# A change to a kernel

A Trainium2 kernel in raw Bass. Each change is traced through the code before it is run; then its result is given, and at the end why.

## The inputs

From the reference program:

~~~python
kernel_name = 'mk_adaln_ffn_d2_seqx_r8_0a114b'
~~~

The reference program's inputs, by name, type and shape:

~~~text
x: float32 [32, 32, 256]
cond_2048: float32 [32, 256]
L0_cond_b: float32 [256]
L0_ffn_attn_norm_w: float32 [256]
L0_ffn_q_w: float32 [2048, 256]
L0_ffn_k_w: float32 [512, 256]
L0_ffn_v_w: float32 [512, 256]
L0_ffn_o_w: float32 [256, 2048]
L0_ffn_q_norm_w: float32 [128]
L0_ffn_k_norm_w: float32 [128]
L0_ffn_ffn_norm_w: float32 [256]
L0_ffn_gate_w: float32 [8, 256]
L0_ffn_wg: float32 [8, 176, 256]
L0_ffn_wu: float32 [8, 176, 256]
L0_ffn_wd: float32 [8, 256, 176]
L1_cond_ada_w: float32 [256, 1536]
L1_cond_ada_b: float32 [1536]
L1_cond_qkv_w: float32 [256, 6144]
L1_cond_qkv_b: float32 [6144]
L1_cond_out_w: float32 [2048, 256]
L1_cond_out_b: float32 [256]
L1_cond_ffn_w1: float32 [256, 1024]
L1_cond_ffn_b1: float32 [1024]
L1_cond_ffn_w2: float32 [1024, 256]
L1_cond_ffn_b2: float32 [256]
L1_ffn_A: float32 [8, 64, 256]
L1_ffn_B: float32 [8, 256, 64]
L1_ffn_Wr: float32 [8, 256]
L1_ffn_br: float32 [8]
~~~

## The kernel

This version passes the check below. Parts that the changes do not touch are left out, as marked.

~~~python
from contextlib import ExitStack
import numpy as np
import concourse.bass as bass
from concourse import mybir
ALU = mybir.AluOpType
ACT = mybir.ActivationFunctionType
F32 = mybir.dt.float32
U32 = mybir.dt.uint32
F32R = mybir.dt.float32r
AX_X = mybir.AxisListType.X
P = 128
D = 256
DH = 128
DK = D // P
BATCH, SEQ = 32, 32
TOK = BATCH * SEQ
TILES = TOK // P
BT = P // SEQ
HQ, HKV = 16, 4
REP = HQ // HKV
BANK = 512
CHUNKS = TOK // BANK
CB = BANK // SEQ
CT = BANK // P
QKV0 = 2 * HKV * DH + HQ * DH
NPROJ = QKV0 // BANK
NE, INTER = 8, 176
EI = NE * INTER
MI = EI // P
GROUPS = HQ // 4
MLP = 4 * D
MM = MLP // P
# ... lines 33 to 39 left out
RAWS = 4
STREAM = 3 * D
SS = 3
# ... lines 43 to 55 left out
def build_program(nc, x_tok, x_T, cond_T, cols, consts, rope_w, w_qkv0, w_o0, w_gate0, w_moe, w_ada,
                  w_attn1, w_ffn1, w_lora, w_r, out):
    with ExitStack() as ctx:
        def sb(name, shape, dt=F32):
            return ctx.enter_context(nc.sbuf_tensor(name, shape, dt))
        def sem(name):
            return ctx.enter_context(nc.semaphore(name))
# ... lines 63 to 69 left out
        xT = sb("xT", [P, DK, TOK])
        yT = sb("yT", [P, DK, TOK])
        act_hi = sb("act_hi", [P, DK, TOK], F32R)
        act_lo = sb("act_lo", [P, DK, TOK], F32R)
        hid = sb("hid", [P, TILES, D])
# ... lines 75 to 80 left out
        raw_s = sb("raw_s", [P, SS * STREAM])
# ... lines 82 to 89 left out
        stat = sb("stat", [P, 48])
# ... lines 91 to 97 left out
        rt = sb("rt", [P, 10, TILES, NE])
        ridx = sb("ridx", [P, TILES, 8], U32)
        bst = sb("bst", [P, TILES, 8])
        ps = ctx.enter_context(nc.psum_tensor("ps", [P, 8, BANK], F32))
        comb_dram = nc.dram_tensor("comb_dram", [2, NE, TOK], F32, kind="Internal").ap()
        def c_(name, k=0, n=1):
            return col[:, COLS[name][0] + k:COLS[name][0] + k + n]
        def k_(name):
            return cst[:, CONSTS[name][0]:CONSTS[name][1]]
        ident = k_("ident")
        raw_p = raw_w[:].rearrange("p (s n) -> p s n", s=RAWS)
# ... lines 109 to 115 stand in the diff
        def carve(sizes):
            at, found = 0, []
# ... lines 118 to 133 left out
        raw_, qr, kn, r2, qkT, v0_ = carve([NR * BANK, NQK, BANK, BANK, NQK, 2 * BANK])
        raw = raw_.rearrange("p (r n) -> p r n", r=NR)
# ... lines 136 to 142 stand in the diff
        cb = cb_.rearrange("p (r n) -> p r n", r=3)
        qT1, kT1 = carve([4 * BANK, 4 * BANK])
# ... lines 145 to 160 left out
        down_hi, down_lo = (w[:, 10:12, :].rearrange("p a b -> p (a b)")[:, 0:SS * D].rearrange("p (r n) -> p r n", r=SS)
# ... lines 162 to 164 left out
        def f32(ap):
            return ap.bitcast(F32)
        def batches(ap, n):
            return ap.rearrange("p (b l) -> p b l", b=n)
        def over(ap, n):
            return ap.unsqueeze(len(ap.shape)).broadcast_to([*ap.shape, n])
# ... lines 171 to 178 left out
        ld_piece = [sem(f"ld_piece{i}") for i in range(RAWS)]
        ld_late = [sem(f"ld_late{i}") for i in range(NPROJ - RAWS)]
        ld_ada = sem("ld_ada")
        ld_small = sem("ld_small")
        ld_xtok = sem("ld_xtok")
        ld_o0 = sem("ld_o0")
        ld_slice = [sem(f"ld_slice{i}") for i in range(SS)]
        st_comb = sem("st_comb")
        ld_cb = [sem(f"ld_cb{i}") for i in range(SS)]
        ld_cb1 = [sem(f"ld_cb1_{i}") for i in range(CHUNKS * MR)]
        ld_tail = sem("ld_tail")
        stored = sem("stored")
        s_out1 = sem("out1")
        s_proj1 = sem("proj1")
        s_piece_lo = sem("piece_lo")
        s_o0_head = sem("o0_head")
        s_combT_ready = sem("combT_ready")
        s_hm_ready = sem("hm_ready")
        s_hm_used = sem("hm_used")
        s_slice_lo = sem("slice_lo")
        s_hmk_used = sem("hmk_used")
        s_selT_ready = sem("selT_ready")
        s_y_ready = sem("y_ready")
# ... lines 202 to 207 stand in the diff
        s_roped = sem("roped")
        s_nrm_ready = sem("nrm_ready")
        s_ada_mm = sem("ada_mm")
        s_bd_zero = sem("bd_zero")
        s_frstd = sem("frstd")
# ... lines 213 to 223 left out
        s_proj0 = sem("proj0")
# ... lines 225 to 233 left out
        s_hid_attn = sem("hid_attn")
        s_gsh = sem("gsh")
        s_gexp = sem("gexp")
        s_combT_psum = sem("combT_psum")
# ... lines 238 to 240 left out
        s_moe_u = sem("moe_u")
# ... lines 242 to 271 left out
        s_hnT = sem("hnT")
        s_h2_f32 = sem("h2_f32")
        s_h2_ready = sem("h2_ready")
        s_hn_ready = sem("hn_ready")
        s_glog = sem("glog")
        s_comb = sem("comb")
# ... lines 278 to 294 left out
        QK = NPROJ - 1
        ORDER = (QK - 1, *range(QK - 1), QK)
        QK_BANK = (2, 3, 0, 1, 2)
        Y_FIRST, Y_REST = slice(0, 2), slice(2, TILES)
        U = GROUPS * CHUNKS
        NP1 = 4 * GROUPS
        NM = CHUNKS * MI
# ... lines 302 to 309 stand in the diff
               + [(m, c) for c in range(CHUNKS) for m in range(MM - SS, MM)])
        LORA = [(m, c) for c in range(CHUNKS) for m in (0, 3, 1, 2)]
        def parts_of(n, f):
            if MI <= n < MI + MM:
# ... lines 314 to 316 left out
        def conv_out(q, b, tiles):
            c, s = divmod(q, PAIR)
            rows = slice(SEQ * b, SEQ * (b + 1))
            src = ps[SEQ * q:SEQ * (q + 1), 4:8, :].rearrange("p e (i t b) -> p e i t b", i=SEQ // 2, b=BT)
# ... lines 321 to 330 left out
        def _(sp):
            sp.dma_start(col[:], cols).then_inc(ld_cols, 16)
            sp.dma_start(cst[:], consts).then_inc(ld_consts, 16)
            sp.dma_start(xT[:], x_T).then_inc(ld_x, 16)
            for i in range(NPROJ):
                sp.dma_start(raw0(i), w_qkv0[ORDER[i]]).then_inc(ld_piece[i] if i < RAWS else ld_late[i - RAWS], 16)
# ... lines 337 to 340 left out
            sp.dma_start(cond[:], cond_T).then_inc(ld_ada, 16)
            sp.dma_start(wada, w_ada).then_inc(ld_ada, 16)
# ... lines 343 to 356 stand in the diff
                while at < P:
                    e = (lo + at) // width
                    n = min(P - at, (e + 1) * width - lo - at)
                    parts.append((e, at, n))
                    at += n
                if len(parts) == 1:
                    e, at, n = parts[0]
# ... lines 364 to 384 stand in the diff
            sp.dma_start(raw_t[:, 1, 2 * D:3 * D], w_lora[MR - 1, :, D:2 * D]).then_inc(ld_tail, 16)
            for i in range(8, NP1):
                sp.wait_ge(s_piece_lo, NPROJ + i - RAWS + 1)
                sp.dma_start(raw_p[:, i % RAWS, :], w_attn1[i]).then_inc(ld_piece[i % RAWS], 16)
            for f in range(SS, MM + MR - 1):
                sp.wait_ge(s_slice_lo, MI + f - SS + 1)
                src = w_ffn1[f] if f < MM else w_lora[f - MM]
                sp.dma_start(raw_t[:, f % SS, 0:2 * D], src).then_inc(ld_slice[f % SS], 16)
            for c in range(CHUNKS):
# ... lines 394 to 400 stand in the diff
            for t in range(TILES):
# ... lines 402 to 405 left out
        def _(pool):
            G = nc.gpsimd
            done = [0]
            def link(ins):
                done[0] += 1
                ins.then_inc(s_pool_chain, 1)
                pool.wait_ge(s_pool_chain, done[0])
            def inv_root(dst, src, n, scale, eps, done_sem):
                link(G.tensor_scalar(dst, src, scale, eps, ALU.mult, ALU.add))
                G.tensor_tensor(dst, dst, half[:, 0:n], ALU.pow).then_inc(done_sem, 1)
            def piece_lo(i, raw, slot):
                pool.wait_ge(s_piece_hi, i + 1)
                G.tensor_tensor(flat(w_lo[:, slot]), raw, flat(f32(w_hi[:, slot])),
                                ALU.subtract).then_inc(s_piece_lo, 1)
            def slice_lo(n, f, parts, last=True):
                pool.wait_ge(s_slice_hi, n + 1)
                hi, lo = parts_of(n, f)
                ins = G.tensor_tensor(flat(lo[:, 0:parts, :]), raw_t[:, f % SS, 0:parts * P],
                                      flat(f32(hi[:, 0:parts, :])), ALU.subtract)
                if last:
                    ins.then_inc(s_slice_lo, 1)
# ... lines 427 to 430 left out
            def stats0(t):
                pool.wait_ge(s_squares, (4 * QK + 1) * t + 1)
# ... lines 433 to 435 left out
                for a, n in ((0, HKV), (HKV, HQ)):
                    pool.wait_ge(s_squares, (4 * QK + 1) * t + 1 + HKV if a == 0 else (4 * QK + 1) * (t + 1))
                    if t >= 2:
                        pool.wait_ge(s_s0_taken, t - 1)
                        pool.wait_ge(s_roped, QK * (t - 1))
                    dst = nrt[:, t % 2, a:a + n]
                    link(G.tensor_scalar(dst, ssq[:, t % 2, a:a + n], r, r, ALU.mult, ALU.mult))
                    link(G.tensor_scalar(dst, dst, 1.0 / DH, 1e-6, ALU.mult, ALU.add))
# ... lines 444 to 467 stand in the diff
                                f32(act_hi[:, :, t * P:(t + 1) * P]), ALU.subtract).then_inc(done_sem, 1)
            for c in range(CHUNKS):
                for t in range(c * CT, (c + 1) * CT + 2):
                    if t < (c + 1) * CT:
                        pool.wait_ge(s_lnst, t + 1)
                        inv_root(stat[:, 32 + t:33 + t], bst[:, t, 7:8], 1, 1.0, 1e-6, s_lrstd)
# ... lines 474 to 492 left out
            pool.wait_ge(s_slice_hi, MI + MM + 2)
            G.tensor_tensor(flat(strm_lo[:, MM % SS, 2:4, :]), raw_t[:, 0, 2 * D:3 * D],
                            flat(f32(strm_hi[:, MM % SS, 2:4, :])), ALU.subtract).then_inc(s_slice_lo, 1)
# ... lines 496 to 498 left out
        def _(act):
            A = nc.scalar.activation
            squares = [0]
            def square(src, n, total):
                if squares[0] >= 3:
                    act.wait_ge(s_squares, squares[0] - 2)
                A(junk[:, squares[0] % 3, 0:n], src, ACT.Square, accum_out=total).then_inc(s_squares, 1)
                squares[0] += 1
            def piece_hi(i, raw_slot, slot):
                act.wait_ge(ld_piece[raw_slot], 16 * ((i - NPROJ) // RAWS + 2))
                A(flat(w_hi[:, slot]), raw_p[:, raw_slot, :], ACT.Copy).then_inc(s_piece_hi, 1)
            def slice_hi(n, f, parts, last=True):
                uses = f // SS + 1 if n < MI else (MI - 1 - f % SS) // SS + 1 + f // SS + 1
                act.wait_ge(ld_slice[f % SS], 16 * uses)
# ... lines 513 to 521 stand in the diff
                act.dma_start(shifts[SEQ * g:SEQ * (g + 1), :], flat_w(g, run)).then_inc(ld_shifts, 16)
# ... lines 523 to 526 left out
            def piece0_hi(i):
                act.wait_ge(ld_piece[i] if i < RAWS else ld_late[i - RAWS], 16)
                A(flat(w_hi[:, i]), raw0(i), ACT.Copy).then_inc(s_piece_hi, 1)
            def take_conv(tiles):
                for q in range(PAIR):
                    for b in range(BT):
                        A(*conv_out(q, b, tiles), ACT.Copy).then_inc(s_y_act, 1)
            def take_y(t):
                act.wait_ge(s_ytok_T, t + 1)
                for m in range(DK):
                    A(act_hi[:, m, t * P:(t + 1) * P], ps[:, Y_BANK, m * P:(m + 1) * P], ACT.Copy,
                      scale=c_("anw", m)).then_inc(s_yhi, 1)
            def square_y(t):
                square(hid[:, t, :], D, stat[:, t:t + 1])
            def exp0(t):
                act.wait_ge(s_s0_shifted, t + 1)
                A(sm_e[:], sm_s[:], ACT.Exp).then_inc(s_e0, 1)
            def take_proj(t, k):
                n = NPROJ * t + k
                act.wait_ge(s_proj0, n + 1)
                src = ps[:, k % 4, :]
                if k == NPROJ - 1:
# ... lines 549 to 551 left out
                    A(v0[:, t % 2, :], src, ACT.Copy, scale=stat[:, 8 + t:9 + t]).then_inc(s_v0_ready, 1)
# ... lines 553 to 555 left out
                if t >= 1:
                    act.wait_ge(s_roped, QK * (t - 1) + k if k else QK * t)
                A(raw[:, k, :], src, ACT.Copy).then_inc(s_raw_ready, 1)
# ... lines 559 to 563 left out
            def take_qkT(t):
                if t >= 1:
                    act.wait_ge(s_s0, t)
                for k in range(QK):
                    f = QK * t + k
                    act.wait_ge(s_qkT_in_psum, f + 1)
                    A(qkT[:, k * BANK:(k + 1) * BANK], ps[:, QK_BANK[k], :], ACT.Copy).then_inc(s_qkT_copied, 1)
                    if k == 3 and t + 1 < TILES:
# ... lines 572 to 577 stand in the diff
                for b in range(BT):
                    act.wait_ge(s_pv0, BT * t + b + 1)
                    A(attnT4[:, :, b, :], ps[:, 4 + b, :].rearrange("p (h q) -> p h q", h=HQ),
                      ACT.Copy).then_inc(s_pv0_copied, 1)
# ... lines 582 to 588 left out
            for i in range(3, NPROJ):
                piece0_hi(i)
            take_conv(Y_REST)
            for s in range(TILES + 1):
# ... lines 593 to 617 stand in the diff
                    act.wait_ge(s_hm_used, n - 1)
                A(hid_hi[:, n % 2, :], hm[:, n % 3, :], ACT.Copy).then_inc(s_hm_hi, 1)
            def gate(n):
                act.wait_ge(s_moe_g, n + 1)
# ... lines 622 to 643 stand in the diff
                act.wait_ge(s_zT, t + 1)
                src = ps[:, 6 + t % 2, 0:D].rearrange("p (m n) -> p m n", m=DK)
                A(xT[:, :, t * P:(t + 1) * P], src, ACT.Copy).then_inc(s_xT1_copied, 1)
            def mod_hi(n, t, src):
                act.wait_ge(s_mod, n + 1)
                A(act_hi[:, :, t * P:(t + 1) * P], src.rearrange("p (m n) -> p m n", m=DK),
                  ACT.Copy).then_inc(s_mod_hi, 1)
            def take_proj1(u):
                j = u // CHUNKS
                for k in range(12):
# ... lines 654 to 660 left out
                    src = ps[:, n % 2, :]
# ... lines 662 to 690 left out
            for u in range(U + 1):
# ... lines 692 to 701 left out
                if u < U:
                    for i in ((4 * j + 6, 4 * j + 7, 4 * j + 8) if u % CHUNKS == CHUNKS - 1 else (4 * j + 5,)):
                        if WSLOTS <= i < NP1:
                            used_sem, count = piece_free(i)
# ... lines 706 to 768 left out
        def _(dve):
            done = [0]
            V = nc.vector
            def link(ins):
                done[0] += 1
                ins.then_inc(s_dve_chain, 1)
                dve.wait_ge(s_dve_chain, done[0])
# ... lines 776 to 788 left out
            for r in range(4):
                i = slice(r * SEQ // 4, (r + 1) * SEQ // 4)
                n = DK * SEQ // 4
                src = shifts.rearrange("p (i m l) -> p i m l", i=SEQ, m=DK)[:, i].rearrange(every)[:, :, ::-1]
# ... lines 793 to 816 left out
            def rope(t):
                for k in range(QK):
                    m = QK * t + k
                    at = (k + 1) % QK
                    dve.wait_ge(s_raw_ready, QK * t + at + 1)
                    src = raw[:, at, :]
                    i = 0
                    if k == 0 and t >= 1:
                        dve.wait_ge(s_qkT_in_psum, QK * t)
                    if k == QK - 1:
                        dve.wait_ge(s_nrm_ready, 2 * t + 1)
                        link(V.tensor_tensor(kn.rearrange("p (h d) -> p h d", h=4), src.rearrange("p (h d) -> p h d", h=4),
                                             over(nrm[:, t % 2, 0:HKV], DH), ALU.mult))
                        src = kn
                        i = 2
                    s4 = src.rearrange("p (h d) -> p h d", h=4)
                    q4 = qr[:, k * BANK:(k + 1) * BANK].rearrange("p (h d) -> p h d", h=4)
                    r4 = r2.rearrange("p (h d) -> p h d", h=4)
                    halves = "p h (x d) -> p h x d"
                    V.tensor_tensor(q4, s4, rep(tables[:, i, :], 4), ALU.mult)
                    link(V.tensor_tensor(r4.rearrange(halves, x=2), s4.rearrange(halves, x=2)[:, :, ::-1, :],
                                         rep(tables[:, i + 1, :], 4).rearrange(halves, x=2), ALU.mult))
                    V.tensor_tensor(q4, q4, r4, ALU.add).then_inc(s_roped, 1)
                    dve.wait_ge(s_roped, m + 1)
# ... lines 841 to 845 left out
            def softmax0_tail(t):
                softmax_ratio(s_e0, t + 1)
                if t >= 1:
                    dve.wait_ge(s_pv0, BT * t)
                V.transpose(flat(pT[:]), flat(sm_e[:])).then_inc(s_bd0, 1)
            def softmax1_tail(u):
# ... lines 852 to 854 left out
                for b in range(BT):
                    rows = slice(SEQ * b, SEQ * (b + 1))
                    V.transpose(bd[rows, u % 2, :, b, :], sm_e[rows]).then_inc(s_bd1, 1)
            def softmax0_head(t):
                dve.wait_ge(s_nrm_ready, 2 * t + 2)
                dve.wait_ge(s_s0, t + 1)
                V.tensor_tensor(sm_s[:], ps[:, 4, :].rearrange("p (h k) -> p h k", h=HQ),
                                over(nrm[:, t % 2, HKV:HKV + HQ], SEQ), ALU.mult).then_inc(s_s0_taken, 1)
# ... lines 863 to 892 stand in the diff
                                    over(c_("adab", 0, NADA), BATCH), ALU.add).then_inc(s_ada_ready, 1)
# ... lines 894 to 913 stand in the diff
                    link(V.tensor_tensor(rt[:, 0, g], logits, rep(bias, g.stop - g.start), ALU.add))
                    src = rt[:, 0, g]
                link(V.tensor_reduce(bst[:, g, 0], src, AX_X, ALU.max))
                return V.tensor_tensor(rt[:, 1, g], src, over(bst[:, g, 0], NE), ALU.subtract)
            def probs(g=slice(0, TILES)):
                link(V.tensor_reduce(bst[:, g, 1], rt[:, 2, g], AX_X, ALU.add))
                link(V.reciprocal(bst[:, g, 2], bst[:, g, 1]))
                link(V.tensor_tensor(rt[:, 3, g], rt[:, 2, g], over(bst[:, g, 2], NE), ALU.mult))
                for t in range(g.start, g.stop):
                    ins = V.max(rt[:, 4, t, :], rt[:, 3, t, :])
                link(ins)
                for t in range(g.start, g.stop):
                    ins = V.max_index(ridx[:, t, :], rt[:, 4, t, :], rt[:, 3, t, :])
                link(ins)
# ... lines 928 to 950 stand in the diff
                                ALU.mult).then_inc(s_hm32, 1)
                dve.wait_ge(s_hm_hi, n + 1)
                V.tensor_tensor(hid_lo[:, n % 2, :], hm[:, n % 3, :], f32(hid_hi[:, n % 2, :]),
                                ALU.subtract).then_inc(s_hm_ready, 1)
            for n in range(NM):
                dve.wait_ge(s_sg_ready, n + 1)
                dve.wait_ge(s_moe_u, n + 1)
# ... lines 958 to 964 stand in the diff
            dve.wait_ge(ld_xtok, 16)
            def residual1(a):
                c = 2 * a // CT
                dve.wait_ge(s_hm_used, NM - CHUNKS * (CHUNKS - 1 - c))
                t2 = slice(2 * a, 2 * a + 2)
                link(V.tensor_tensor(hid[:, t2, :], ps[:, a, :].rearrange("p (b n) -> p b n", b=2), hid[:, t2, :], ALU.add))
                V.tensor_tensor(xres[:, t2, :], xres[:, t2, :], hid[:, t2, :], ALU.add).then_inc(s_x1_ready, 1)
            def ln_stats(src, t, done_sem):
                link(V.bn_stats(bst[:, t, 0:6], src))
                V.bn_aggr(bst[:, t, 6:8], bst[:, t, 0:6]).then_inc(done_sem, 1)
            def ln_apply(dst, src, t, r, done_sem):
                V.tensor_scalar(dst, src, bst[:, t, 6:7], stat[:, r + t:r + t + 1], ALU.subtract,
                                ALU.mult).then_inc(done_sem, 1)
            def modulate(src, n, t, dst, ring, scale, shift, done_sem):
# ... lines 979 to 985 left out
                V.tensor_tensor(m4, m4, over(ada[:, shift * DK:(shift + 1) * DK, b4], SEQ), ALU.add).then_inc(s_mod, 1)
# ... lines 987 to 1015 left out
            def add_out(u):
                j, c = divmod(u, CHUNKS)
                dve.wait_ge(s_out1, 4 * (u + 1))
                for m in range(DK):
                    dst, src = yT[:, m, c * BANK:(c + 1) * BANK], ps[:, 6 + m, :]
# ... lines 1021 to 1120 left out
        def _(pe):
# ... lines 1122 to 1159 left out
            def keep_warm(n, bank, at=0):
                for _ in range(n):
                    nc.tensor.transpose(ps[:, bank, at:at + P], ident, ident)
# ... lines 1163 to 1194 left out
            def scores0(t):
# ... lines 1196 to 1203 left out
                pe.wait_ge(s_qkT_copied, QK * (t + 1))
# ... lines 1205 to 1211 left out
            def pv0(t):
                pe.wait_ge(s_v0_ready, t + 1)
                pe.wait_ge(s_bd0, t + 1)
                if t >= 1:
                    pe.wait_ge(s_hid_attn, t)
                for j in range(HKV):
                    for b in range(BT):
                        rows = slice(SEQ * b, SEQ * (b + 1))
# ... lines 1220 to 1223 left out
                            last.then_inc(s_pv0, 1)
            TURNS = ((0,), (1, 2), (3,), ())
# ... lines 1226 to 1236 stand in the diff
                        turn_qk(t + 1, TURNS[h // REP])
                        if h // REP == 2 and t + 2 < TILES:
                            turn_y(t + 2)
                    if t + 1 < TILES and h == HQ - 3:
                        turn_qk(t + 1, (QK - 1,))
# ... lines 1242 to 1253 stand in the diff
                last.then_inc(s_glog, 1)
            turn_y(0)
            for s in range(TILES + 1):
                if s < TILES:
                    proj(s, range(NPROJ - 2 if s >= 1 else NPROJ))
                if s == 0:
# ... lines 1260 to 1263 left out
                            last = mm(ps[:, 4, n * BATCH:(n + 1) * BATCH], wada[:, m, n * P:(n + 1) * P], cond[:, m, :],
                                      start=(m == 0), stop=(m == DK - 1))
# ... lines 1266 to 1281 stand in the diff
                if s < TILES:
                    if s == 0:
                        turn_qk(0, range(QK - 1))
# ... lines 1285 to 1295 stand in the diff
            def moe_up(n):
                m, c = MOE[n]
# ... lines 1298 to 1332 stand in the diff
            def turn_z(t):
                pe.wait_ge(s_z_ready, t + 1)
# ... lines 1335 to 1337 left out
                for m in range(DK):
                    nc.tensor.transpose(ps[:, 4 + t % 2, m * P:(m + 1) * P], z[:, t % 2, m * P:(m + 1) * P], ident)
# ... lines 1340 to 1555 left out
        np.tile(causal, (BT, 1)), np.tile(np.arange(NE), (P, 1))], axis=1).astype(np.float32)
# ... lines 1557 to 1604 left out
~~~

## The check

Each version is built for the chip and then run in the instruction-level simulator with its race detector on. The run must end, and the outputs must be finite and agree with the reference within bounds. A version can fail by a data race, a semaphore race, a deadlock, NaN or inf, wrong values, a read of memory that it has not written, or a refusal by the build. The simulator fills memory that was never written with NaN and refuses most reads of bytes that still belong to an earlier tile. The race detector takes semaphore waits and drains, with what follows from them, as order. Queue order serves between TensorE's matmuls and transposes, except in the row-tile case below; on another engine it does not order a compute instruction's write after an earlier compute instruction's read, whatever the distance. It also counts as data races, when nothing orders them, two engines on one PSUM bank and 32-partition quadrant, reads included; two matmuls from different row tiles of one tiling mode into one bank and quadrant; and two Pool instructions in which different Q7 cores both read or both write the same 16 partitions, the cores being counted from each operand's start partition. A wait on an engine's compute instruction covers its earlier compute instructions. Most reads of SBUF or PSUM bytes last written under another tensor's name are refused, padding included.

## Change 1, to the kernel above

~~~diff
--- before.py
+++ after.py
@@ -109,7 +109,8 @@
         wo0 = raw_w[:].rearrange("p (h n) -> p h n", h=HQ)
         raw_t = raw_s[:].rearrange("p (s n) -> p s n", s=SS)
         raw_x = xres[:].rearrange("p t n -> p (t n)").rearrange("p (s n) -> p s n", s=NPROJ - RAWS)
-        attnT = raw_s[:, 0:4 * BANK]
+        attnT = xT[:].rearrange("p m n -> p (m n)")
+        hn = yT[:].rearrange("p m n -> p (m n)").rearrange("p (t n) -> p t n", t=TILES)
         attnT4 = attnT.rearrange("p (h b q) -> p h b q", h=HQ, b=BT)
         ropew = sm_e[:].rearrange("p h k -> p (h k)").rearrange("p (i d) -> p i d", i=4)
         wada = bd[:].rearrange("p r a b c -> p (r a b c)")[:, 0:DK * 6 * D].rearrange("p (m n) -> p m n", m=DK)
@@ -136,7 +137,6 @@
         v0 = v0_.rearrange("p (r n) -> p r n", r=2)
         h2_, cmbT, sg_, hu_, hm_, cb_ = carve([DK * TOK, TOK, 2 * BANK, 2 * BANK, 3 * BANK, 3 * TOK])
         h2 = h2_.rearrange("p (m n) -> p m n", m=DK)
-        hn = cb_[:, 0:3 * D].rearrange("p (r n) -> p r n", r=3)
         hu = hu_.rearrange("p (r n) -> p r n", r=2)
         sg = sg_.rearrange("p (r n) -> p r n", r=2)
         hm = hm_.rearrange("p (r n) -> p r n", r=3)
@@ -202,6 +202,10 @@
         s_pool_chain = sem("pool_chain")
         s_piece_hi = sem("piece_hi")
         s_slice_hi = sem("slice_hi")
+        s_down_hi = sem("down_hi")
+        s_down_lo = sem("down_lo")
+        s_hsq = sem("hsq")
+        s_h2_hi = sem("h2_hi")
         s_squares = sem("squares")
         s_yrstd = sem("yrstd")
         s_s0_taken = sem("s0_taken")
@@ -302,8 +306,16 @@
         NF = CHUNKS * MM
         NL = CHUNKS * MR
         HD = DH // 2
-        MOE = [(m, c) for m in range(MI - 2) for c in range(CHUNKS)] + [
-            (MI - 2, 0), (MI - 1, 0), (MI - 2, 1), (MI - 1, 1)]
+        MOE = ([(m, c) for c in range(CHUNKS) for m in range(SS)]
+               + [(m, c) for m in range(SS, MI - 2) for c in range(CHUNKS)]
+               + [(m, c) for c in range(CHUNKS) for m in range(MI - 2, MI)])
+        UNIT = {mc: n for n, mc in enumerate(MOE)}
+        EARLY = TILES - 1
+        PIECE_TURNS = (9, 11, 13, 15)
+        def up_turn(f):
+            return UNIT[f - SS, CHUNKS - 1] + 1
+        def down_turn(f):
+            return UNIT[f - SS, CHUNKS - 1] + 3
         Z_BEHIND = (4, 6, 8, 10)
         FFN = ([(m, c) for c in range(CHUNKS) for m in range(SS)]
                + [(m, c) for m in range(SS, MM - SS) for c in range(CHUNKS)]
@@ -343,14 +355,8 @@
             sp.wait_ge(s_piece_lo, NPROJ)
             sp.dma_start(wo0, w_o0).then_inc(ld_o0, 16)
             sp.dma_start(xres[:], x_tok).then_inc(ld_xtok, 16)
-            sp.wait_ge(s_o0_head, HQ * TILES)
             for f in range(SS):
                 sp.dma_start(raw_t[:, f, :], w_moe[f]).then_inc(ld_slice[f], 16)
-            for i in range(RAWS):
-                sp.dma_start(raw_p[:, i, :], w_attn1[i]).then_inc(ld_piece[i], 16)
-            sp.wait_ge(s_combT_ready, CHUNKS)
-            sp.dma_start(comb_dram[0], cmbT[0:NE, :]).then_inc(st_comb, 16)
-            sp.wait_ge(st_comb, 16)
             def spread(dst, layer, m, width, done_sem, s=slice(0, TOK)):
                 lo, at = m * P, 0
                 parts = []
@@ -364,21 +370,33 @@
                     parts = [(e, 0, n // 2), (e, n // 2, n - n // 2)]
                 for e, at, n in parts:
                     sp.dma_start(dst[at:at + n, :], comb_dram[layer, e:e + 1, s].broadcast_to([n, s.stop - s.start])).then_inc(done_sem, 16)
-            for m in range(MI):
-                if m >= SS:
-                    sp.wait_ge(s_hm_ready, CHUNKS * (m - SS + 1))
+            for c in range(CHUNKS):
+                for f in ((SS,), (SS + 1, SS + 2))[c]:
+                    sp.wait_ge(s_down_lo, f - SS + 1)
+                    sp.dma_start(raw_t[:, f % SS, :], w_moe[f]).then_inc(ld_slice[f % SS], 16)
+                s = slice(c * BANK, (c + 1) * BANK)
+                sp.wait_ge(s_combT_ready, c + 1)
+                sp.dma_start(comb_dram[0, :, s], cmbT[0:NE, s]).then_inc(st_comb, 16)
+                sp.wait_ge(st_comb, 16 * (c + 1))
+                for m in range(SS):
+                    spread(cb[:, m, s], 0, m, INTER, ld_cb[m], s)
+            sp.wait_ge(s_o0_head, HQ * TILES)
+            for i in range(RAWS):
+                sp.dma_start(raw_p[:, i, :], w_attn1[i]).then_inc(ld_piece[i], 16)
+            for m in range(SS, MI):
+                if m >= 2 * SS:
+                    sp.wait_ge(s_down_lo, m - SS + 1)
+                    sp.dma_start(raw_t[:, m % SS, :], w_moe[m]).then_inc(ld_slice[m % SS], 16)
+                sp.wait_ge(s_hm_ready, UNIT[m - SS, CHUNKS - 1] + 1)
                 spread(cb[:, m % SS, :], 0, m, INTER, ld_cb[m % SS])
-                if m >= SS:
-                    sp.wait_ge(s_slice_lo, m - SS + 1)
-                    sp.dma_start(raw_t[:, m % SS, :], w_moe[m]).then_inc(ld_slice[m % SS], 16)
-                if m in (6, 7):
-                    i = m - 2
+                if m in (8, 9):
+                    i = m - 4
                     sp.wait_ge(s_piece_lo, NPROJ + i - RAWS + 1)
                     sp.dma_start(raw_p[:, i % RAWS, :], w_attn1[i]).then_inc(ld_piece[i % RAWS], 16)
             for i in range(6, 8):
                 sp.wait_ge(s_piece_lo, NPROJ + i - RAWS + 1)
                 sp.dma_start(raw_p[:, i % RAWS, :], w_attn1[i]).then_inc(ld_piece[i % RAWS], 16)
-            sp.wait_ge(s_slice_lo, MI)
+            sp.wait_ge(s_down_lo, MI)
             for f in range(SS):
                 sp.dma_start(raw_t[:, f, 0:2 * D], w_ffn1[f]).then_inc(ld_slice[f], 16)
             sp.dma_start(raw_t[:, 0, 2 * D:3 * D], w_lora[MR - 1, :, 0:D]).then_inc(ld_tail, 16)
@@ -394,7 +412,7 @@
                 s = slice(c * BANK, (c + 1) * BANK)
                 sp.wait_ge(s_selT_ready, c + 1)
                 sp.dma_start(comb_dram[1, :, s], selT[0:NE, s]).then_inc(st_comb, 16)
-                sp.wait_ge(st_comb, 16 * (c + 2))
+                sp.wait_ge(st_comb, 16 * (CHUNKS + c + 1))
                 for n in range(c * MR, (c + 1) * MR):
                     m = LORA[n][0]
                     spread(cb1[:, m, s], 1, m, RANK, ld_cb1[n], s)
@@ -444,24 +462,48 @@
                     link(G.tensor_tensor(dst, dst, half[:, 0:n], ALU.pow))
                     G.tensor_scalar(nrm[:, t % 2, a:a + n], dst, r, 1.0 if a == 0 else DH ** -0.5,
                                     ALU.mult, ALU.mult).then_inc(s_nrm_ready, 1)
+            def rstd_h(t):
+                pool.wait_ge(s_hsq, t + 1)
+                inv_root(stat[:, 24 + t:25 + t], stat[:, 16 + t:17 + t], 1, 1.0 / D, 1e-6, s_frstd)
             for t in range(TILES):
                 stats0(t)
+                if t >= 2:
+                    rstd_h(t - 2)
                 if t == 0:
                     pool.wait_ge(s_ada_mm, 1)
                     G.memset(bd[:], 0.0).then_inc(s_bd_zero, 1)
-            for t, n in ((0, TILES - 1), (TILES - 1, 1)):
-                pool.wait_ge(s_squares, (4 * QK + 1) * TILES + t + n)
-                inv_root(stat[:, 24 + t:24 + t + n], stat[:, 16 + t:16 + t + n], n, 1.0 / D, 1e-6, s_frstd)
-            def moe_slice_lo(f):
-                slice_lo(f, f, 4, last=False)
+            def h2_lo(t):
+                s = slice(t * P, (t + 1) * P)
+                pool.wait_ge(s_h2_hi, t + 1)
+                G.tensor_tensor(act_lo[:, :, s], h2[:, :, s], f32(act_hi[:, :, s]),
+                                ALU.subtract).then_inc(s_h2_ready, 1)
+            def up_lo(f):
+                slice_lo(f, f, 4)
+            def down_part_lo(f):
+                pool.wait_ge(s_down_hi, f + 1)
                 G.tensor_tensor(down_lo[:, f % SS, :], raw_t[:, f % SS, 2 * D:3 * D], f32(down_hi[:, f % SS, :]),
-                                ALU.subtract).then_inc(s_slice_lo, 1)
-            for f in range(SS):
-                moe_slice_lo(f)
-            for f in range(SS, MI):
-                moe_slice_lo(f)
-                if f - SS < RAWS:
-                    piece_lo(NPROJ + f - SS, raw_p[:, (f - SS) % RAWS, :], f - SS)
+                                ALU.subtract).then_inc(s_down_lo, 1)
+            rstd_h(EARLY - 1)
+            h2_lo(0)
+            h2_lo(1)
+            up_lo(0)
+            down_part_lo(0)
+            for t in range(2, EARLY):
+                h2_lo(t)
+            for f in range(1, SS):
+                up_lo(f)
+                down_part_lo(f)
+            rstd_h(EARLY)
+            h2_lo(EARLY)
+            for n in range(NM):
+                for f in range(SS, MI):
+                    if n == up_turn(f):
+                        up_lo(f)
+                    if n == down_turn(f):
+                        down_part_lo(f)
+                if n in PIECE_TURNS:
+                    i = PIECE_TURNS.index(n)
+                    piece_lo(NPROJ + i, raw_p[:, i % RAWS, :], i)
             def mod_lo(n, t, src, done_sem):
                 pool.wait_ge(s_mod_hi, n + 1)
                 G.tensor_tensor(act_lo[:, :, t * P:(t + 1) * P], src.rearrange("p (m n) -> p m n", m=DK),
@@ -513,9 +555,8 @@
                 ins = A(flat(parts_of(n, f)[0][:, 0:parts, :]), raw_t[:, f % SS, 0:parts * P], ACT.Copy)
                 if last:
                     ins.then_inc(s_slice_hi, 1)
-            def moe_slice_hi(f):
-                slice_hi(f, f, 4, last=False)
-                A(down_hi[:, f % SS, :], raw_t[:, f % SS, 2 * D:3 * D], ACT.Copy).then_inc(s_slice_hi, 1)
+            def down_part_hi(f):
+                A(down_hi[:, f % SS, :], raw_t[:, f % SS, 2 * D:3 * D], ACT.Copy).then_inc(s_down_hi, 1)
             run = P * DK * SEQ // 4
             flat_w = lambda g, n: bass.AP(tensor=cond_T.tensor, offset=cond_T.offset + g * run, ap=[[1, SEQ], [1, n]])
             for g in range(BT - 1):
@@ -572,6 +613,19 @@
                         take_y(t + 1)
                 if t + 1 < TILES:
                     square_y(t + 1)
+            def square_h(t):
+                act.wait_ge(s_hid_attn, t + 1)
+                A(hn[:, t, :], hid[:, t, :], ACT.Square, accum_out=stat[:, 16 + t:17 + t]).then_inc(s_hsq, 1)
+            def norm_h(t):
+                act.wait_ge(s_frstd, t + 1)
+                A(hn[:, t, :], hid[:, t, :], ACT.Copy, scale=stat[:, 24 + t:25 + t]).then_inc(s_hn_ready, 1)
+            def h2_hi(t):
+                s = slice(t * P, (t + 1) * P)
+                act.wait_ge(s_h2_f32, t + 1)
+                A(act_hi[:, :, s], h2[:, :, s], ACT.Copy).then_inc(s_h2_hi, 1)
+            def route_exp(g, count):
+                act.wait_ge(s_gsh, count)
+                A(rt[:, 2, g], rt[:, 1, g], ACT.Exp).then_inc(s_gexp, 1)
             def take_pv0(t):
                 if t >= 1:
                     act.wait_ge(s_o0_head, HQ * t)
@@ -593,25 +647,36 @@
                 if s < TILES:
                     take_proj(s, 0)
                 if s == TILES:
+                    square_h(EARLY - 1)
+                    norm_h(EARLY - 2)
                     exp0(s - 1)
+                    norm_h(EARLY - 1)
+                    h2_hi(0)
+                    h2_hi(1)
+                    act.wait_ge(s_proj0, NPROJ * TILES)
+                    slice_hi(0, 0, 4)
+                    down_part_hi(0)
                 if s < TILES:
                     for k in range(1, 3):
                         take_proj(s, k)
-                if s >= 1:
+                if 1 <= s < TILES:
                     take_pv0(s - 1)
                 if s < TILES:
                     for k in range(3, NPROJ):
                         take_proj(s, k)
                     take_qkT(s)
-                if s >= TILES - 1:
-                    for t in range(TILES - 1) if s == TILES - 1 else (TILES - 1,):
-                        act.wait_ge(s_hid_attn, t + 1)
-                        square(hid[:, t, :], D, stat[:, 16 + t:17 + t])
-            moe_slice_hi(0)
-            act.wait_ge(s_gsh, 1)
-            A(rt[:, 2], rt[:, 1], ACT.Exp).then_inc(s_gexp, 1)
-            moe_slice_hi(1)
-            moe_slice_hi(2)
+                if 2 <= s < TILES:
+                    square_h(s - 2)
+                if 3 <= s < TILES:
+                    norm_h(s - 3)
+            h2_hi(2)
+            take_pv0(TILES - 1)
+            for t in range(3, EARLY):
+                h2_hi(t)
+            route_exp(slice(0, EARLY), 1)
+            for f in range(1, SS):
+                slice_hi(f, f, 4)
+                down_part_hi(f)
             def hidden_hi(n):
                 act.wait_ge(s_hm32, n + 1)
                 if n >= 2:
@@ -622,22 +687,32 @@
                 if n >= 2:
                     act.wait_ge(s_hu_ready, n - 1)
                 A(sg[:, n % 2, :], ps[:, 4 + 2 * (n % 2), :], ACT.Silu).then_inc(s_sg_ready, 1)
+            def take_combT(c):
+                act.wait_ge(s_combT_psum, CT * (c + 1))
+                A(cmbT[0:NE, c * BANK:(c + 1) * BANK], ps[0:NE, 2 + c, :], ACT.Copy).then_inc(s_combT_ready, 1)
+            square_h(EARLY)
+            take_combT(0)
             gate(0)
+            norm_h(EARLY)
             gate(1)
-            act.wait_ge(s_combT_psum, TILES)
-            for c in range(CHUNKS):
-                A(cmbT[0:NE, c * BANK:(c + 1) * BANK], ps[0:NE, 2 + c, :], ACT.Copy).then_inc(s_combT_ready, 1)
-            for n in range(NM):
-                if n >= 2:
+            h2_hi(EARLY)
+            route_exp(slice(EARLY, TILES), 2)
+            gate(2)
+            for n in range(1, NM):
+                if n >= 3:
                     gate(n)
-                if n >= 1:
-                    hidden_hi(n - 1)
-                f = n // CHUNKS + 1
-                if n % CHUNKS == 0 and SS <= f < MI:
-                    act.wait_ge(s_hm_used, CHUNKS * (f - SS + 1))
-                    moe_slice_hi(f)
-                i = n // CHUNKS - 1
-                if n % CHUNKS and 0 <= i < RAWS:
+                if n == 3:
+                    take_combT(1)
+                hidden_hi(n - 1)
+                for f in range(SS, MI):
+                    if n == up_turn(f):
+                        act.wait_ge(s_moe_u, n)
+                        slice_hi(f, f, 4)
+                    if n == down_turn(f):
+                        act.wait_ge(s_hm_used, n - 2)
+                        down_part_hi(f)
+                if n in PIECE_TURNS:
+                    i = PIECE_TURNS.index(n)
                     piece_hi(NPROJ + i, i % RAWS, i)
             hidden_hi(NM - 1)
             def take_x1(t):
@@ -863,30 +938,20 @@
                 dve.wait_ge(s_s0_taken, t + 1)
                 link(V.tensor_reduce(sm_m[:], sm_s[:], AX_X, ALU.max))
                 V.tensor_tensor(sm_s[:], sm_s[:], over(sm_m[:], SEQ), ALU.subtract).then_inc(s_s0_shifted, 1)
-            def norm_h(t):
-                dve.wait_ge(s_frstd, 1 if t < TILES - 1 else 2)
-                if t >= 3:
-                    dve.wait_ge(s_hnT, t - 2)
-                V.tensor_scalar(hn[:, t % 3, :], hid[:, t, :], stat[:, 24 + t:25 + t], None,
-                                ALU.mult).then_inc(s_hn_ready, 1)
             def to_h2(t):
                 dve.wait_ge(s_hnT, t + 1)
                 s = slice(t * P, (t + 1) * P)
-                for m in range(DK):
-                    V.tensor_scalar(h2[:, m, s], ps[:, t % 3, m * P:(m + 1) * P], c_("fnw", m), None,
-                                    ALU.mult).then_inc(s_h2_f32, 1)
-                dve.wait_ge(s_h2_f32, DK * (t + 1))
-                link(V.tensor_copy(act_hi[:, :, s], h2[:, :, s]))
-                V.tensor_tensor(act_lo[:, :, s], h2[:, :, s], f32(act_hi[:, :, s]), ALU.subtract).then_inc(s_h2_ready, 1)
-            for s in range(TILES + 1):
+                V.tensor_tensor(h2[:, :, s], ps[:, t % 3, 0:D].rearrange("p (m n) -> p m n", m=DK),
+                                over(c_("fnw", 0, DK), P), ALU.mult).then_inc(s_h2_f32, 1)
+            def add_h(t):
+                dve.wait_ge(s_o0_head, HQ * (t + 1))
+                dve.wait_ge(s_squares, (4 * QK + 1) * t + 1)
+                V.tensor_tensor(hid[:, t, :], ps[:, 7, 0:D], hid[:, t, :], ALU.add).then_inc(s_hid_attn, 1)
+            for s in range(TILES):
                 if s >= 1:
                     softmax0_head(s - 1)
-                    if s == TILES:
-                        for t in range(3):
-                            norm_h(t)
                     softmax0_tail(s - 1)
-                if s < TILES:
-                    rope(s)
+                rope(s)
                 if s == 0:
                     dve.wait_ge(s_ada_mm, 1)
                     V.tensor_tensor(ada[:], ps[:, 4, 0:NADA * BATCH].rearrange("p (n b) -> p n b", n=NADA),
@@ -894,20 +959,16 @@
                     dve.wait_ge(s_ada_ready, 1)
                     for i in (DK, 4 * DK):
                         link(V.tensor_scalar(ada[:, i:i + DK, :], ada[:, i:i + DK, :], 1.0, None, ALU.add))
-                if s == TILES:
-                    for t in range(TILES - 2):
-                        to_h2(t)
-                        if t + 3 < TILES - 1:
-                            norm_h(t + 3)
                 if s < TILES - 1:
                     y_lo(s + 1)
                 if s >= 1:
-                    dve.wait_ge(s_o0_head, HQ * s)
-                    dve.wait_ge(s_squares, (4 * QK + 1) * (s - 1) + 1)
-                    V.tensor_tensor(hid[:, s - 1, :], ps[:, 7, 0:D], hid[:, s - 1, :], ALU.add).then_inc(s_hid_attn, 1)
-            to_h2(TILES - 2)
-            norm_h(TILES - 1)
-            to_h2(TILES - 1)
+                    add_h(s - 1)
+            softmax0_head(TILES - 1)
+            to_h2(0)
+            to_h2(1)
+            softmax0_tail(TILES - 1)
+            for t in range(2, EARLY):
+                to_h2(t)
             def shifted(logits, bias, g=slice(0, TILES)):
                 src = logits
                 if bias is not None:
@@ -928,23 +989,27 @@
                 link(V.tensor_copy(rt[:, 5, g], ridx[:, g]))
             def one_hot(dst, k, g=slice(0, TILES)):
                 return V.tensor_tensor(dst, rep(k_("iota"), g.stop - g.start), over(rt[:, 5, g, k], NE), ALU.is_equal)
-            dve.wait_ge(s_glog, TILES)
-            shifted(ps[:, 3, 0:TILES * NE].rearrange("p (t e) -> p t e", t=TILES), None).then_inc(s_gsh, 1)
-            dve.wait_ge(s_gexp, 1)
-            probs()
-            link(V.tensor_tensor(bst[:, :, 3], rt[:, 4, :, 0], rt[:, 4, :, 1], ALU.add))
-            link(V.tensor_scalar(bst[:, :, 3], bst[:, :, 3], 1e-9, None, ALU.add))
-            link(V.reciprocal(bst[:, :, 4], bst[:, :, 3]))
-            link(V.tensor_tensor(rt[:, 6], rt[:, 4], over(bst[:, :, 4], NE), ALU.mult))
-            link(one_hot(rt[:, 7], 0))
-            link(one_hot(rt[:, 8], 1))
-            link(V.tensor_tensor(rt[:, 7], rt[:, 7], over(rt[:, 6, :, 0], NE), ALU.mult))
-            link(V.tensor_tensor(rt[:, 8], rt[:, 8], over(rt[:, 6, :, 1], NE), ALU.mult))
-            V.tensor_tensor(rt[:, 9], rt[:, 7], rt[:, 8], ALU.add).then_inc(s_comb, 1)
+            def route0(g, count):
+                dve.wait_ge(s_glog, g.stop)
+                src = ps[:, 3, g.start * NE:g.stop * NE].rearrange("p (t e) -> p t e", e=NE)
+                shifted(src, None, g).then_inc(s_gsh, 1)
+                dve.wait_ge(s_gexp, count)
+                probs(g)
+                link(V.tensor_tensor(bst[:, g, 3], rt[:, 4, g, 0], rt[:, 4, g, 1], ALU.add))
+                link(V.tensor_scalar(bst[:, g, 3], bst[:, g, 3], 1e-9, None, ALU.add))
+                link(V.reciprocal(bst[:, g, 4], bst[:, g, 3]))
+                link(V.tensor_tensor(rt[:, 6, g], rt[:, 4, g], over(bst[:, g, 4], NE), ALU.mult))
+                link(one_hot(rt[:, 7, g], 0, g))
+                link(one_hot(rt[:, 8, g], 1, g))
+                link(V.tensor_tensor(rt[:, 7, g], rt[:, 7, g], over(rt[:, 6, g, 0], NE), ALU.mult))
+                link(V.tensor_tensor(rt[:, 8, g], rt[:, 8, g], over(rt[:, 6, g, 1], NE), ALU.mult))
+                V.tensor_tensor(rt[:, 9, g], rt[:, 7, g], rt[:, 8, g], ALU.add).then_inc(s_comb, 1)
+            route0(slice(0, EARLY), 1)
+            add_h(EARLY)
             def weigh(n):
                 m, c = MOE[n]
                 dve.wait_ge(s_hu_ready, n + 1)
-                dve.wait_ge(ld_cb[m % SS], 32 * (m // SS + 1))
+                dve.wait_ge(ld_cb[m % SS], 32 * (c + 1 if m < SS else m // SS + CHUNKS))
                 if n >= 3:
                     dve.wait_ge(s_hm_ready, n - 2)
                 V.tensor_tensor(hm[:, n % 3, :], hu[:, n % 2, :], cb[:, m % SS, c * BANK:(c + 1) * BANK],
@@ -958,7 +1023,10 @@
                 if n >= 2:
                     dve.wait_ge(s_hm32, n - 1)
                 V.tensor_tensor(hu[:, n % 2, :], sg[:, n % 2, :], ps[:, 5 + 2 * (n % 2), :], ALU.mult).then_inc(s_hu_ready, 1)
+                if n == 0:
+                    to_h2(EARLY)
                 if n == 1:
+                    route0(slice(EARLY, TILES), 2)
                     weigh(0)
                 if n >= 1:
                     weigh(n)
@@ -1226,11 +1294,6 @@
             def oproj(t):
                 pe.wait_ge(s_pv0_copied, BT * (t + 1))
                 for h in range(HQ):
-                    if t == TILES - 1 and h == HQ // 2:
-                        for i in range(3, 6):
-                            turn_h(i)
-                        for i in range(3):
-                            logits0(i)
                     mm(ps[:, 7, 0:D], attnT[:, h * P:(h + 1) * P], wo0[:, h, :], start=(h == 0),
                        stop=(h == HQ - 1)).then_inc(s_o0_head, 1)
                     if t + 1 < TILES and h % REP == REP - 1:
@@ -1242,12 +1305,12 @@
             def turn_h(t):
                 pe.wait_ge(s_hn_ready, t + 1)
                 if t >= 3:
-                    pe.wait_ge(s_h2_f32, DK * (t - 2))
+                    pe.wait_ge(s_h2_f32, t - 2)
                 for m in range(DK):
-                    last = nc.tensor.transpose(ps[:, t % 3, m * P:(m + 1) * P], hn[:, t % 3, m * P:(m + 1) * P], ident)
+                    last = nc.tensor.transpose(ps[:, t % 3, m * P:(m + 1) * P], hn[:, t, m * P:(m + 1) * P], ident)
                 last.then_inc(s_hnT, 1)
             def logits0(t):
-                pe.wait_ge(s_h2_f32, DK * (t + 1))
+                pe.wait_ge(s_h2_f32, t + 1)
                 for m in range(DK):
                     last = mm(ps[:, 3, t * NE:(t + 1) * NE], h2[:, m, tokens(t)], gate_w[:, m, :],
                               start=(m == 0), stop=(m == DK - 1))
@@ -1266,16 +1329,24 @@
                     last.then_inc(s_ada_mm, 1)
                 if s == TILES:
                     pe.wait_ge(ld_small, 48)
-                    keep_warm(26, 3)
                     for t in range(3):
                         turn_h(t)
-                    keep_warm(12, 3)
+                    keep_warm(16, 5)
+                    for t in range(3, 5):
+                        turn_h(t)
+                    for t in range(2):
+                        logits0(t)
+                    keep_warm(8, 5)
                 if s >= 1:
                     if s == 1:
                         pe.wait_ge(ld_o0, 16)
                     pv0(s - 1)
                     if s == TILES:
-                        keep_warm(16, 3)
+                        logits0(2)
+                        for t in range(5, EARLY):
+                            turn_h(t)
+                        for t in range(3, EARLY):
+                            logits0(t)
                     if s < TILES:
                         proj(s, (NPROJ - 2, NPROJ - 1))
                     oproj(s - 1)
@@ -1285,11 +1356,6 @@
                         turn_y(1)
                         turn_qk(0, (QK - 1,))
                     scores0(s)
-            for t in range(3, 6):
-                logits0(t)
-            for t in range(6, TILES):
-                turn_h(t)
-                logits0(t)
             def halves(slice_parts, part, s):
                 hi, lo = slice_parts
                 return [(hi[:, part + k, :], lo[:, part + k, :], act_hi[:, k, s], act_lo[:, k, s]) for k in range(DK)]
@@ -1298,35 +1364,43 @@
                 s = slice(c * BANK, (c + 1) * BANK)
                 if c == 0:
                     pe.wait_ge(s_slice_lo, m + 1)
-                if n < CHUNKS:
+                if m == 0:
                     pe.wait_ge(s_h2_ready, CT * (c + 1))
                 if n >= 2:
                     pe.wait_ge(s_sg_ready, n - 1)
                 split_mm(ps[:, 4 + 2 * (n % 2), :], halves(parts_of(m, m), 0, s)).then_inc(s_moe_g, 1)
+                if n == 1:
+                    turn_h(EARLY)
+                    pe.wait_ge(s_hid_attn, TILES)
                 if n >= 2:
                     pe.wait_ge(s_hu_ready, n - 1)
                 split_mm(ps[:, 5 + 2 * (n % 2), :], halves(parts_of(m, m), DK, s)).then_inc(s_moe_u, 1)
+            def turn_comb(c):
+                pe.wait_ge(s_comb, c + 1)
+                for t in range(CT):
+                    nc.tensor.transpose(ps[0:NE, 2 + c, t * P:(t + 1) * P], rt[:, 9, c * CT + t, :],
+                                        ident).then_inc(s_combT_psum, 1)
             def moe_down(n):
                 m, c = MOE[n]
                 pe.wait_ge(s_hm_ready, n + 1)
+                if c == 0:
+                    pe.wait_ge(s_down_lo, m + 1)
+                elif m == 0:
+                    pe.wait_ge(s_combT_ready, CHUNKS)
                 for t in range(CT):
                     last = split_mm(ps[:, 2 * c + t // 2, (t % 2) * D:(t % 2 + 1) * D],
                                     [(hid_hi[:, n % 2, t * P:(t + 1) * P], hid_lo[:, n % 2, t * P:(t + 1) * P],
                                       down_hi[:, m % SS, :], down_lo[:, m % SS, :])],
                                     start=(m == 0 and t % 2 == 0), stop=(m == MI - 1), skip_group_check=True)
                 last.then_inc(s_hm_used, 1)
-            pe.wait_ge(s_hid_attn, TILES)
+            turn_comb(0)
             for n in range(NM + 2):
                 if n < NM:
                     moe_up(n)
                 if n == 1:
-                    pe.wait_ge(s_comb, 1)
-                    for t in range(TILES):
-                        nc.tensor.transpose(ps[0:NE, 2 + t // CT, (t % CT) * P:(t % CT + 1) * P], rt[:, 9, t, :],
-                                            ident).then_inc(s_combT_psum, 1)
+                    logits0(EARLY)
                 if n == 3:
-                    keep_warm(34, 0)
-                    pe.wait_ge(s_combT_ready, CHUNKS)
+                    turn_comb(1)
                     moe_down(0)
                 if n >= 3:
                     moe_down(n - 2)
~~~

### Trace

1. Hunks in order.
- `attnT` moves from `raw_s` to a view of `xT`; `hn` moves from the carved `cb_` (3 slots) to a view of `yT` (8 slots).
- New semaphores `s_down_hi`, `s_down_lo`, `s_hsq`, `s_h2_hi`.
- `MOE` is reordered; `UNIT`, `up_turn`, `down_turn`, `PIECE_TURNS` and `EARLY` = 7 appear.
- SP: `w_moe` loads are earlier; `comb_dram[0]` and the first three `cb` slots go per chunk on `ld_cb[m]`; later slices wait on `s_down_lo`; `st_comb` offset changes.
- Pool: `rstd_h` per tile, `h2_lo`, split `up_lo`/`down_part_lo`.
- ACT: `square_h`, `norm_h`, `h2_hi`, `route_exp`, `take_combT`, a new gate order.
- DVE: one-instruction `to_h2`, `add_h`, `route0` in two groups, a new `ld_cb` count in `weigh`.
- PE: `turn_h`, `logits0`, `turn_comb`, new `keep_warm` banks, new waits in `moe_down`.

2. Tables. `MOE` units: 0 to 2 are (0,0),(1,0),(2,0); 3 to 5 are (0,1),(1,1),(2,1); 6 is (3,0), 7 is (3,1), up to 17 = (8,1); 18 to 21 are (9,0),(10,0),(9,1),(10,1). That makes 22 = `NM`. `up_turn` for f = 3..10 is 4,5,6,8,10,12,14,16; `down_turn` is two later.

3. Do the new views fit and stay ordered? `xT` has 2*1024 = 2048 columns, `attnT` needs 16*128 = 2048, and `hn` 8*256 = 2048. `take_pv0(0)` waits `s_pv0`, a PE signal that follows the convolution work on that queue. `take_pv0(t)` waits `s_o0_head` 16*t before overwriting. `hn[t]` takes the square's discarded output, then `norm_h(t)` after `s_frstd`, which follows `s_hsq`. What occupied `yT` before is in lines left out, so it stays open.

4. `h2` shares the arena with `raw`. `to_h2(0)` runs on DVE after `rope(7)`, whose waits on `s_raw_ready` cover the ACT writes. `cb` overlaps `qkT` and `v0`; its first DMA waits `s_combT_ready` 1, which comes after `turn_comb(0)` on PE, hence after `pv0(7)`.

5. PSUM. `turn_h(t)` uses bank t%3 and waits `s_h2_f32` t-2, now one increment per tile. `logits0(7)` writes bank 3 after `s_h2_f32` 8, which DVE issues after `route0(0..6)` read bank 3. `turn_comb(1)` writes bank 3 after `s_comb` 2. `moe_down(3)` writes banks 2 and 3 after `s_combT_ready` 2. `moe_up(1)` writes bank 7 after `s_hid_attn` 8. `keep_warm(…, 5)` follows `oproj(6)`'s wait on `s_pv0_copied` 28, so ACT has left bank 5. These hold. `to_h2` has one PSUM input and a broadcast SBUF one, which the Trainium skill's PSUM page allows VectorE.

6. Deadlock around the last tile? ACT: `square_h(7)` needs `s_hid_attn` 8, which DVE gives after `route0(slice(0, 7), 1)`; that needs `s_glog` 7 and `s_gexp` 1, both issued earlier. `norm_h(7)` needs Pool's `rstd_h(7)`, behind `up_lo(1)`, `up_lo(2)`, whose ACT halves are issued before. PE `turn_h(7)` in `moe_up(1)` then runs; `to_h2(7)` follows `hu(0)`; `logits0(7)`; `route_exp` gets `s_gsh` 2 after `hu(1)`, for which `gate(1)` is already issued. No cycle.

7. Slice recycling. ACT at n = 6 does `down_part_hi(3)` after `s_hm_used` 4, which is unit 3 = (0,1), the last reader of slot 0. `slice_hi(3)` at n = 4 waits `s_moe_u` 4, again through (0,1). SP's reload of m = 6 waits `s_down_lo` 4, given at Pool turn 6. For m = 10 it waits `s_down_lo` 8 (turn 12), behind m = 9's `s_hm_ready` 14; ACT needs it at turn 16. Pieces at SP m = 8 wait `s_piece_lo` 7, given at turn 9. All progress.

8. `ld_cb` counts. `INTER` 176 gives two DMAs per `spread`, so 32 each. Slot 1 sees m=1 twice, then 4, 7, 10: 160, and `m // SS + CHUNKS` gives 32*5. The totals agree.

9. Is each value of `ld_cb` tied to its own DMAs? For m < 3, SP issues `spread(cb[:, m, s], 0, m, INTER, ld_cb[m], s)` for c = 0, then again for c = 1 on the same semaphore. `weigh` waits `32 * (c + 1 …)`, so units 0, 1, 2 wait for 32. The Trainium skill's DMA page warns that when two DMAs in flight share one semaphore, a threshold can be reached before the earlier one has landed, and that DMAs of one queue are not ordered. So the c = 1 spread has to come after the 32-wait of the same slot.

10. What holds SP before c = 1: `s_down_lo` 2 and 3 (early), `s_combT_ready` 2, `st_comb` 32. The last concerns only the store to `comb_dram`. `s_combT_ready` 2 comes from `take_combT(1)`, at n == 3 on ACT, before `hidden_hi(2)`. By then ACT has done `hidden_hi(0)` and `hidden_hi(1)`, whose `s_hm32` waits 1 and 2 cover `weigh(0)` and `weigh(1)`. Slots 0 and 1 are thereby ordered.

11. Slot 2: `weigh(2)` waits `ld_cb[2]` >= 32. Could something else put it before `take_combT(1)`? `gate(3)` waits `s_moe_g` 4 and `s_hu_ready` 2. PE `moe_up(3)` waits `s_h2_ready` 8, `s_sg_ready` 2, `s_hu_ready` 2; `turn_comb(1)` waits `s_comb` 2, given in DVE's n == 1 trip before `weigh(0)`. Unit 2's `hu` and `weigh(2)` come after all of these on DVE. `moe_down(0)` is issued after `turn_comb(1)`. Nothing requires `weigh(2)`, nor any other wait on `ld_cb[2]`.

12. So four DMAs of 16 can be in flight on `ld_cb[2]`: two for chunk 0, two for chunk 1. The wait for 32 can be met by a mixture, and `weigh(2)` could then read `cb[:, 2, 0:512]` before it landed. The layer-1 counterpart keeps `ld_cb1` with one semaphore per (chunk, slice), so that hazard is absent there.

13. Remaining: `st_comb` is waited for after each store, with 16*(2+c+1) for layer 1, consistent. `s_squares` loses eight increments; any later wait counting them would be in left-out lines.

14. Weighing: the ordering of `ld_cb[2]` is the one hole in the printed lines, and it exists on every schedule as a missing order even if usual timing lets `weigh(2)` pass first. The values would probably be right in such a run, so the expected report is a semaphore race on the wait for 32 in `weigh(2)`.

Verdict before the run: it fails with a semaphore race (chance of passing: 22 in 100).

### Result

The version failed with a semaphore race.

~~~text
SemaphoreRace: SP (I-95) increments semaphore 120:ld_cb2 from 32 to 48 and is not ordered after DVE (I-2841)'s wait for it >= 32, which can be met by SP (I-82) (incremented it to 16), SP (I-83) (incremented it to 32) and also by SP (I-83) (incremented it to 32) and this update: on hardware the wait may pass after either.
~~~

## Trying a fix

Steps 9 to 12 found this fault: SP I-95 is a chunk 1 spread raising `ld_cb2` from 32 to 48, unordered after DVE I-2841's wait for 32 in `weigh(2)`. SP must first wait for `s_hm32`, which each `weigh` raises after its `ld_cb` wait.

~~~diff
--- before.py
+++ after.py
@@ -380,4 +380,6 @@
                 sp.wait_ge(st_comb, 16 * (c + 1))
                 for m in range(SS):
+                    if c:
+                        sp.wait_ge(s_hm32, UNIT[m, c - 1] + 1)
                     spread(cb[:, m, s], 0, m, INTER, ld_cb[m], s)
             sp.wait_ge(s_o0_head, HQ * TILES)
~~~

For slots 0, 1 and 2 the new waits ask for 1, 2 and 3 on `s_hm32`, so each second spread follows the 32-wait of its slot. `weigh(2)` needs `hu(2)`, the chunk 0 spread and `hidden_hi(1)`, all issued without chunk 1 of `cb`, and the loads of slices 3 to 5 stand before the new waits, so no cycle appears. The main risk is a second fault in left-out lines, such as a stale `s_squares` count or an earlier use of `yT`. Chance of passing: 83 in 100.

The patched version passed the check.

The run confirms that the fault is gone and that the new waits close no cycle; the patched version was not run on a chip. The patch cures the fault, since SP now issues the chunk 1 spread of slot 2 only after `weigh(2)`. It gives up the overlap of that spread, and of SP's later loads, with `weigh(2)`. The waits for slots 0 and 1 repeat an order already there. The try's word "must" was too strong: by the rule below, a wait by SP for `ld_cb[m]` to reach 32 before the chunk 1 spread would also have given the missing order. Layer 1 needs no mending.

## Why change 1 failed

The rule: an increment that a wait did not count is safe when it is ordered after that wait, or after the increments that the wait counted. Here it was neither: SP issued the chunk 1 spread of slot 2 after waits that cover neither `weigh(2)`'s wait nor the completion of the chunk 0 spread. The Trainium skill's DMA page says that engines finish independently, so a later DMA's completions can fill the count. On a chip `weigh(2)` could then read part of `cb[:, 2, 0:512]` before it lands; harm possible, not run. The original kernel spread each slot's full width once, and refilled it only after `s_hm_ready` reached `CHUNKS * (m - SS + 1)`.

The trace in hindsight. The forecast before the first run was right, and steps 9 to 12 decided it. The message's 48 is the first chunk 1 increment, a value that the trace did not write out. Step 9's last sentence is too strict: the chunk 1 spread may also come after the two increments that the wait for 32 counts. Recounted, the `MOE` units, the turns, the `s_down_lo` and `s_piece_lo` counts and the 160 for slot 1 agree with the code. Step 4's overlaps of `h2` with `raw` and of `cb` with `qkT` and `v0` rest on carve sizes partly left out, and step 3 left the earlier users of `yT` open. The patched version keeps those views and passes, so the check found no fault in them; step 13's later `s_squares` counts are settled likewise.

To carry over. When one DMA fill is split into several on the same semaphore, check for each slot separately that the later part's increments are ordered after the wait for the first part, or after the increments which that wait counts; otherwise add one of these orders or give each part its own semaphore.
